# A change to a kernel

A Trainium2 kernel in raw Bass. Each change is traced through the code before it is run; then its result is given, and at the end why.

## The inputs

From the reference program:

~~~python
kernel_name = 'mk_conv_attn_hybrid_d2_conv_nchw256_r4_57004c'
~~~

The reference program's inputs, by name, type and shape:

~~~text
x: float32 [8, 64, 56, 56]
L0_conv_weight: float32 [64, 576]
L1_attn_Wq: float32 [64, 64]
L1_attn_bq: float32 [64]
L1_attn_Wk: float32 [64, 64]
L1_attn_bk: float32 [64]
L1_attn_Wv: float32 [64, 64]
L1_attn_bv: float32 [64]
L1_ffn_gate_w: float32 [64, 16]
L1_ffn_gate_b: float32 [16]
L1_ffn_w1: float32 [16, 64, 128]
L1_ffn_w2: float32 [16, 64, 128]
L1_ffn_w3: float32 [16, 128, 64]
~~~

## The kernel

This version passes the check below. Parts that the changes do not touch are left out, as marked.

~~~python
import concourse.bass as bass
from concourse import mybir
from contextlib import ExitStack
f32 = mybir.dt.float32
f32r = mybir.dt.float32r
i32 = mybir.dt.int32
u32 = mybir.dt.uint32
ALU = mybir.AluOpType
ACT = mybir.ActivationFunctionType
AX = mybir.AxisListType
BATCHES, CHANNELS, SIDE = 8, 64, 56
TOKENS = SIDE * SIDE
ROWS = 8
CHUNK = ROWS * SIDE
CHUNKS = TOKENS // CHUNK
ALL = BATCHES * CHUNKS
TILE = 112
PER = CHUNK // TILE
TILES = TOKENS // TILE
# ... lines 20 to 22 left out
EXPERTS, HIDDEN, TOP = 16, 128, 2
SLOTS = 128
SORTED_MOST = TOP * TOKENS // SLOTS + EXPERTS - 1
SLICE = -(-SORTED_MOST // CHUNKS)
PAIRS = SLICE // 2
# ... lines 28 to 30 left out
ALL_PAIRS = PAIRS * (CHUNKS - 1) + LAST_PAIRS
FX_PARTS = ((0, 3), (3, PAIRS))
OCOLS = CHANNELS + 1
GN_EPS, LN_EPS = 1e-5, 1e-5
ONE = 1
ROWS_MOVED = 16 * TOP * PER
# ... lines 37 to 58 stand in the diff
KEY_TILES = -(-TOKENS // 128)
GIVING = TILES - KEY_TILES
OWN = PER - GIVING
# ... lines 62 to 67 stand in the diff
    engine.wait_ge(sem, value)
    engine.nop(nofuse=True)
def moved(count, parity):
    return (count + 1 - parity) // 2 * ROWS_MOVED
class Link:
    def __init__(self, engine, sem, start):
        self.engine, self.sem, self.start, self.count = engine, sem, start, 0
    def __call__(self, instruction, apart=False):
        instruction.then_inc(self.sem, 1)
        self.count += 1
        (wait_apart if apart else type(self.engine).wait_ge)(self.engine, self.sem, ONE + self.start + self.count)
class At:
    def __init__(self, u, c):
        self.u, self.c, self.static = u, c, isinstance(c, int)
# ... lines 82 to 94 stand in the diff
    def scatters(self):
        return [CHUNKS * (self.u - 1) + c for c in SCATTERS[self.c]] if 0 <= self.u - 1 < BATCHES else []
# ... lines 97 to 105 stand in the diff
        ends = self.n == ALL + LAG["experts"] - 1
        return [At(*divmod(n, CHUNKS)) for n in range(self.n - 1, self.n + ends) if ALL <= n < ALL + LAG["experts"]]
    def combined_before(self):
        return sum(len(At(*divmod(n, CHUNKS)).combines()) for n in range(self.n))
    def batch(self, stage):
        return (self.n - LAG[stage]) // CHUNKS
    def pair_count(self):
        return LAST_PAIRS if self.static and self.chunk("experts") == CHUNKS - 1 else PAIRS
    def pairs_before(self):
        index = self.index("experts")
        return index // CHUNKS * ALL_PAIRS + index % CHUNKS * PAIRS
    def chunk(self, stage):
        return self.index(stage) - CHUNKS * self.batch(stage)
# ... lines 119 to 121 left out
def expert_steps(at):
# ... lines 123 to 126 left out
    here = [k for k, (mine, _) in enumerate(pairs) if mine.n == at.n]
    if here and here[-1] == len(pairs) - 1:
        here += [len(pairs) + k for k in range(3)]
    for place, k in enumerate(here):
# ... lines 131 to 137 left out
def build(nc, x, conv_w, wq, bq, wk, bk, wv, bv, gate_w, gate_b, w1, w2, w3, out):
    def scratch(name, shape):
        return nc.dram_tensor(name, shape, f32, kind="Internal").ap()
    sorted_x = [scratch(f"sorted_x{p}", (2 * ALL_PAIRS * SLOTS, 2 * CHANNELS)) for p in range(2)]
    sorted_y = [scratch(f"sorted_y{p}", (2 * ALL_PAIRS * SLOTS, CHANNELS)) for p in range(2)]
# ... lines 143 to 146 left out
    with ctx:
        def sb(name, shape, dt=f32):
            return ctx.enter_context(nc.sbuf_tensor(name, shape, dt))
# ... lines 150 to 153 left out
        before = sb("before", [TILE, TILE])
# ... lines 155 to 177 left out
        gn_mean, gn_d, gn_q, gn_e, gn_var, gn_rstd, gn_bias = [
            sb(f"gn_{n}", [128, 1]) for n in ("mean", "d", "q", "e", "var", "rstd", "bias")]
        xh = sb("xh", [128, ROWS + 1, SIDE])
# ... lines 181 to 188 stand in the diff
        ln2_c = sb("ln2_c", [TILE, PER, CHANNELS])
        ln_q = sb("ln_q", [TILE, PER, CHANNELS])
        xn = sb("xn", [TILE, PER, 2, CHANNELS], f32r)
# ... lines 192 to 199 stand in the diff
        z_s = sb("z_s", [128, CHUNK])
        row_inv = sb("row_inv", [TILE, PER])
        t_now = sb("t_now", [TILE, PER, CHANNELS])
        xn2 = sb("xn2", [TILE, TILES, 2, CHANNELS], f32r)
# ... lines 204 to 210 left out
        gates = sb("gates", [TILE, 4, 2, TILES])
# ... lines 212 to 226 left out
        slot = sb("slot", [TILE, 4, TOP, TILES], u32)
        fx = sb("fx", [SLOTS, SLICE, 2, CHANNELS])
# ... lines 229 to 237 left out
        got = [[sb(f"got{p}_{m}", [TILE, PER, CHANNELS]) for m in range(TOP)] for p in range(2)]
# ... lines 239 to 245 left out
        ps_y = pb("ps_y", [128, 512])
        ps_z = pb("ps_z", [128, 512])
        started = ctx.enter_context(nc.semaphore("started"))
# ... lines 249 to 261 stand in the diff
        block = ctx.enter_context(nc.Block())
        def cols(c):
# ... lines 264 to 269 stand in the diff
            k = key_tiles(p)
# ... lines 271 to 281 left out
        def _(sp):
# ... lines 283 to 308 left out
            def load_slice(at, part):
                nxt = At(at.next_u, at.next_c) if at.static else None
                active, b, c, count = (at.active("experts"), at.batch("experts"), at.chunk("experts") + 1, PAIRS) \
# ... lines 312 to 384 left out
        def _(pool):
# ... lines 386 to 429 left out
            for p in range(2):
                for c in range(CHUNKS):
                    many = min(SLICE, 2 * ALL_PAIRS - c * SLICE)
                    for half in range(2):
                        g.dma_start(sorted_x[p][c * SLICE * SLOTS:(c * SLICE + many) * SLOTS, half * CHANNELS:(half + 1) * CHANNELS]
# ... lines 435 to 442 stand in the diff
                wait_apart(pool, s["r_xn_ready"], ONE + m + 1)
# ... lines 444 to 486 stand in the diff
            iterations(pool, body)
        @block.scalar
        def _(act):
            a = nc.scalar
            act.wait_ge(started, 1)
            def normed(at):
                n = at.index("pre")
                act.wait_ge(s["gn_scale_ready"], ONE + at.batch("pre") + 1)
                act.wait_ge(s["xh_in"], ONE + (n + 1) * 64)
                act.wait_ge(s["conv_done"], ONE + n)
                parts = [(slice(64 * half, 64 * half + 64), halo(at, half)) for half in range(2)] \
                    if at.c in (0, CHUNKS - 1) else [(slice(0, 128), slice(0, ROWS + 1))]
                for here, rows in parts:
# ... lines 500 to 514 stand in the diff
                n = at.index("pre")
                act.wait_ge(s["xt_done"], ONE + n + 1)
# ... lines 517 to 519 left out
            def turned2(at):
                r = at.index("post")
                act.wait_ge(s["r_t_done"], ONE + r + 1)
                act.wait_ge(s["logit_done"], ONE + r)
                a.activation(xn2T[:], ps_y[:, 0:CHUNK], ACT.Copy).then_inc(s["r_t_ready"], 1)
            def gate_exp(at):
                r = at.index("post")
                act.wait_ge(s["gate_d_ready"], ONE + r + 1)
# ... lines 528 to 533 left out
            def expert(at, name, pair):
                f = at.pairs_before() + pair
                if name == "fx":
                    act.wait_ge(s["fx_t_done"], ONE + f + 1)
                    act.wait_ge(s["h_done"], ONE + f)
                    a.activation(fxT[:], ps_z[:, 0:2 * SLOTS], ACT.Copy).then_inc(s["fxT_ready"], 1)
                elif name == "hidden":
                    act.wait_ge(s["h_done"], ONE + f + 1)
                    act.wait_ge(s["hid_ready"], ONE + f)
                    a.activation(th[:], (ps_x if at.attends else ps_s[f % 2])[:].rearrange("p (t m h) -> p t m h", t=2, m=2)[:, :, 0, :],
                                 ACT.Tanh, scale=0.5).then_inc(s["th_ready"], 1)
                elif name == "turn":
                    act.wait_ge(s["ht_done"], ONE + f + 1)
                    act.wait_ge(s["y_done"], ONE + f)
                    a.activation(hidT[:], (ps_z if at.attends else ps_m[0])[:, 0:2 * SLOTS], ACT.Copy).then_inc(s["ht_ready"], 1)
                elif name == "down":
                    act.wait_ge(s["y_done"], ONE + f + 1)
                    if pair == 0:
                        act.wait_ge(s[f"fy_out{at.index('experts') % 2}"], ONE + at.index("experts") // 2 * 16)
# ... lines 553 to 567 stand in the diff
                for i in range(KEY_TILES):
                    if at.attends:
                        act.wait_ge(s["s_done"], ONE + at.n * KEY_TILES + (i + 1))
                        a.activation(prob[(at.n * KEY_TILES + i) % PROBS][:], ps_s[(at.n * KEY_TILES + i) % 2][:, 0:CHUNK], ACT.Exp).then_inc(s["p_ready"], 1)
                    if i == Z_AFTER and at.active("post"):
                        act.wait_ge(s["pv_done"], ONE + (at.index("post") + 1) * KEY_TILES)
                        act.wait_ge(s["outp_done"], ONE + at.index("post"))
                        a.activation(z_s[:], ps_o[:, 0:CHUNK], ACT.Copy).then_inc(s["z_ready"], 1)
# ... lines 576 to 578 left out
                    for place, k in at.combines():
                        if i == COMBINED_AT[place]:
                            combined(k)
# ... lines 582 to 593 stand in the diff
        def _(dve):
# ... lines 595 to 614 left out
            v.tensor_scalar(qk_hi[:], ps_y[:, 0:128], 0.125, None, ALU.mult).then_inc(s["qk_hi_ready"], 1)
            dve.wait_ge(s["qk_hi_ready"], ONE + 1)
            v.scalar_tensor_tensor(out=qk_lo[:], in0=ps_y[:, 0:128], scalar=0.125, in1=qk_hi[:].bitcast(f32),
                                   op0=ALU.mult, op1=ALU.subtract).then_inc(s["qk_ready"], 1)
            def expert_weights(pair):
                dve.wait_ge(s["w12_in"], ONE + (pair + 1) * 4 * 16)
                for m, raw in enumerate((th, up)):
                    hi, lo = [part[:, bass.ds(pair * 2, 2), m * HIDDEN:(m + 1) * HIDDEN] for part in w12]
                    v.tensor_copy(hi, raw[:]).then_inc(s["w12_link"], 1)
                    dve.wait_ge(s["w12_link"], ONE + pair * 2 + m + 1)
# ... lines 625 to 639 stand in the diff
                    dve.wait_ge(s["image_in"], ONE + CHUNKS * 32)
                    for c in range(CHUNKS):
                        v.bn_stats(gn_stats[:, c, :], first_image[c]).then_inc(s["stats_done"], 1)
                else:
                    dve.wait_ge(s["x_st_in"], ONE + (n - CHUNKS + 1) * 32)
                    v.bn_stats(gn_stats[:, bass.ds(at.c, 1), :].rearrange("p a b -> p (a b)"), x_st[:]).then_inc(s["stats_done"], 1)
# ... lines 646 to 652 left out
            def deviation(b):
# ... lines 654 to 659 left out
            def scale(b):
                link = Link(dve, s["gn_link"], b * 4 + 3)
                dve.wait_ge(s["gn_var_done"], ONE + b + 1)
                v.tensor_scalar(gn_var[:], ps_y[:, 1:2], GN_EPS, None, ALU.add).then_inc(s["gn_var_ready"], 1)
                dve.wait_ge(s["gn_rstd_ready"], ONE + b + 1)
                link(v.tensor_tensor(gn_q[:], gn_mean[:], gn_rstd[:], ALU.mult))
                v.tensor_scalar(gn_bias[:], gn_q[:], -1.0, None, ALU.mult).then_inc(s["gn_scale_ready"], 1)
            def border(at):
                n = at.index("pre")
                if at.c in (0, CHUNKS - 1):
                    dve.wait_ge(s["conv_done"], ONE + n)
                    edge = xg[0:64, 0:1, :] if at.c == 0 else xg[64:128, ROWS:ROWS + 1, :]
                    v.memset(edge, 0.0).then_inc(s["border_ready"], 1)
            def conv(at):
                n = at.index("pre")
                dve.wait_ge(s["conv_done"], ONE + n + 1)
# ... lines 676 to 685 stand in the diff
                dve.wait_ge(s["ln_rstd"], ONE + n + 1)
                if at.c < CHUNKS - 1:
                    parts = [(slice(0, PER), v_s[p][0:TILE, tiles(at.c), KEYS])]
                else:
                    parts = [(slice(0, OWN), v_s[p][0:TILE, KEY_TILES - OWN:KEY_TILES, KEYS]),
                             (slice(OWN, PER), v_give[:, :, KEYS])]
                    dve.wait_ge(s["given"], ONE + at.batch("pre") * (TILE // GIVEN) * 16)
# ... lines 693 to 696 left out
                dve.wait_ge(s["xt_done"], ONE + n)
# ... lines 698 to 700 left out
                for here, token in parts:
                    last = v.tensor_tensor(xn[:, here, 1, KEYS], token, xn[:, here, 0, KEYS].bitcast(f32), ALU.subtract)
# ... lines 703 to 709 stand in the diff
            def reduces(n, which):
                for m in which:
                    dve.wait_ge(s["max_done"], ONE + n * TILES + (m + 1))
                    v.tensor_reduce(max_part[:, m % PER, m // PER:m // PER + 1],
                                    ps_m[m % 2][0:TILE, 0:CHUNK], AX.X, ALU.max).then_inc(s["max_red"], 1)
            def max_total(n):
                dve.wait_ge(s["max_red"], ONE + (n + 1) * TILES)
                dve.wait_ge(s["shiftT_done"], ONE + n)
                v.tensor_reduce(max_neg[:], max_part[:], AX.X, ALU.max, negate=True).then_inc(s["maxneg_ready"], 1)
            def attended(at):
# ... lines 720 to 739 stand in the diff
                    dve.wait_ge(s[f"scattered{(r - CHUNKS) % 2}"], ((r - CHUNKS) // 2 + 1) * ROWS_MOVED)
                dve.wait_ge(s["r_rstd"], ONE + r + 1)
                link = Link(dve, s["xn2_link"], r * 2)
                hi, lo = [xn2[:, tiles(at.chunk("post")), part, :] for part in range(2)]
                link(v.tensor_tensor(ln2_c[:], ln2_c[:], ln2_s[:, 3, :].unsqueeze(2).to_broadcast([TILE, PER, CHANNELS]),
# ... lines 745 to 752 stand in the diff
                                gate_bb[:].unsqueeze(1).to_broadcast([TILE, PER, EXPERTS]), ALU.add)\
                    .then_inc(s["logit_used"], 1)
                wait_apart(dve, s["logit_used"], ONE + r + 1)
# ... lines 756 to 765 stand in the diff
                                           expert_f[:].unsqueeze(1).to_broadcast([TILE, PER, EXPERTS]),
                                           top_f[:, :, m:m + 1].to_broadcast([TILE, PER, EXPERTS]), ALU.is_equal)
                link(last)
            def gates_of(at):
                r, b, here = at.index("post"), at.batch("post"), tiles(at.chunk("post"))
                link = Link(dve, s["gates_link"], r * 2)
                dve.wait_ge(s["gate_e_ready"], ONE + r + 1)
# ... lines 773 to 777 left out
            def route_pick(b):
                dve.wait_ge(s["gate_ready"], ONE + (b + 1) * CHUNKS)
                v.tensor_tensor(picks[:], pick1[:], pick2[:], ALU.add).then_inc(s["picks_ready"], 1)
            def route_total(b, link):
                dve.wait_ge(s["total_done"], ONE + b + 1)
                v.tensor_copy(flat3(in_tile), ps_y[0:TILE, 0:EXPERTS * TILES]).then_inc(s["total_ready"], 1)
                dve.wait_ge(s["total_ready"], ONE + b + 1)
            def route_rank(b, link):
                link(v.tensor_tensor_scan(flat3(upto), not_first[:], flat3(in_tile), 0.0, ALU.mult, ALU.add))
                link(v.tensor_scalar(total_i[:], upto[:, :, TILES - 1], float(SLOTS - 1), None, ALU.add))
                link(v.tensor_tensor(upto[:], upto[:], in_tile[:], ALU.subtract))
                dve.wait_ge(s["rank_done"], ONE + b + 1)
                v.tensor_tensor(flat3(upto), flat3(upto), ps_y[0:TILE, 0:EXPERTS * TILES], ALU.add).then_inc(s["rank_ready"], 1)
                dve.wait_ge(s["rank_ready"], ONE + b + 1)
            def route_runs(b, link):
                shift = SLOTS.bit_length() - 1
                link(v.tensor_scalar(total_i[:], total_i[:], shift, shift, ALU.arith_shift_right, ALU.arith_shift_left))
                link(v.tensor_copy(padded[:], total_i[:]))
                link(v.tensor_tensor_scan(run_end[:], ones[:, 0:EXPERTS], padded[:], 0.0, ALU.mult, ALU.add))
                link(v.tensor_tensor(run_start[:], run_end[:], padded[:], ALU.subtract))
            def route_start(b, link):
                link(v.tensor_tensor(upto[:], upto[:], run_start[:].unsqueeze(2).to_broadcast([TILE, EXPERTS, TILES]), ALU.add))
            def route_slot(b, link, m):
                link(v.tensor_tensor(picks[:], (pick1, pick2)[m][:], upto[:], ALU.mult))
                link(v.tensor_reduce(slot_f[:, m, :], picks[:].rearrange("p e t -> p t e"), AX.X, ALU.add))
            def route_slots(b, link):
                v.tensor_copy(slot[:, b % 4, :, :], slot_f[:]).then_inc(s["slots_ready"], 1)
                dve.wait_ge(s["slots_ready"], ONE + b + 1)
            def route_experts(b, link, part):
                share = SORTED_TILES // 5
                these = slice(part * share, (part + 1) * share)
                ended = flat3(picks)[:, 0:share * EXPERTS].rearrange("p (j e) -> p j e", e=EXPERTS)
                link(v.tensor_tensor(ended, run_end[:].unsqueeze(1).to_broadcast([TILE, share, EXPERTS]),
                                     tile_f[:, these].unsqueeze(2).to_broadcast([TILE, share, EXPERTS]), ALU.is_le))
                link(v.tensor_reduce(tile_expert_f[:, these], ended, AX.X, ALU.add))
                if part == 4:
                    link(v.tensor_scalar(tile_expert_f[:], tile_expert_f[:], float(EXPERTS - 1), None, ALU.min))
                    link(v.tensor_tensor(digits[:], tile_expert_f[:].rearrange("p (a b) -> p a b", b=SLICE),
                                         digit[:].unsqueeze(1).to_broadcast([TILE, CHUNKS, SLICE]), ALU.mult))
                    for m, (first, last) in enumerate(FX_PARTS):
# ... lines 818 to 827 stand in the diff
                    dve.wait_ge(s["th_ready"], ONE + f + 1)
                    both = (ps_x if at.attends else ps_s[f % 2])[:].rearrange("p (t m h) -> p t m h", t=2, m=2)
                    v.scalar_tensor_tensor(out=up[:], in0=th[:], scalar=1.0, in1=both[:, :, 0, :],
                                           op0=ALU.add, op1=ALU.mult).then_inc(s["f_link"], 1)
                    dve.wait_ge(s["f_link"], ONE + f + 1)
                    dve.wait_ge(s["ht_done"], ONE + f)
                    v.tensor_tensor(hid[:], up[:], both[:, :, 1, :], ALU.mult).then_inc(s["hid_ready"], 1)
            def combine(k):
                b, c = divmod(k, CHUNKS)
                dve.wait_ge(s[f"gathered{k % 2}"], (k // 2 + 1) * ROWS_MOVED)
# ... lines 838 to 840 left out
                for m in range(TOP):
                    last = v.tensor_tensor(got[k % 2][m][:], got[k % 2][m][:], gates[:, b % 4, m, tiles(c)].unsqueeze(2)
                                           .to_broadcast([TILE, PER, CHANNELS]), ALU.mult)
                link(last)
# ... lines 845 to 863 stand in the diff
                        if step == i and name in events and at.active(stage):
# ... lines 865 to 867 left out
                            combine(k)
# ... lines 869 to 889 stand in the diff
            iterations(dve, body)
        @block.tensor
        def _(pe):
# ... lines 893 to 908 left out
            def maxima(n, u, which):
                for m in which:
                    if m == 0:
                        pe.wait_ge(s["qa_ready"], ONE + n + 1)
                    if m >= 2:
                        pe.wait_ge(s["max_red"], ONE + n * TILES + (m - 1))
# ... lines 915 to 917 left out
                    if m == TILES - PER:
# ... lines 919 to 925 stand in the diff
                pe.wait_ge(s["maxneg_ready"], ONE + n + 1)
# ... lines 927 to 930 left out
            def scores(at, i):
# ... lines 932 to 934 left out
                    pe.wait_ge(s["q_ready"], ONE + at.n + 1)
# ... lines 936 to 942 stand in the diff
                         start=False, stop=True).then_inc(s["s_done"], 1)
            def weigh(n, u, first):
                if first == 0:
                    pe.wait_ge(s["z_ready"], ONE + n)
                    pe.wait_ge(s["given"], ONE + (u + 1) * (TILE // GIVEN) * 16)
# ... lines 948 to 961 left out
            def conv(at):
# ... lines 963 to 974 left out
            def tokens(at):
# ... lines 976 to 981 left out
            def turned(at):
# ... lines 983 to 990 left out
            def queries(n, u, c):
                bank_y.take(("q_ready", n + 1))
                pe.wait_ge(s["k_ready"], ONE + n + 1)
                for first, last, keys in keys_of(u % 2, c):
                    t.matmul(ps_y[:, first:last], qk_hi[:], keys, start=True, stop=False)
                    done = t.matmul(ps_y[:, first:last], qk_lo[:], keys, start=False, stop=True)
                done.then_inc(s["q_done"], 1)
            def attended(at):
# ... lines 999 to 1005 left out
            def turned2(at):
# ... lines 1007 to 1012 left out
            def gate(at):
                r = at.index("post")
                bank_y.take(("logit_used", r + 1))
                for j in range(PER):
                    last = t.matmul(ps_y[0:TILE, j * EXPERTS:(j + 1) * EXPERTS], xn2T[:, j * TILE:(j + 1) * TILE],
                                    gate_s[:], start=True, stop=True)
                last.then_inc(s["logit_done"], 1)
# ... lines 1020 to 1025 left out
            def mean(at):
# ... lines 1027 to 1031 left out
            def variance(at):
# ... lines 1033 to 1037 left out
            def route_total(b):
                bank_y.take(("total_ready", b + 1))
                pe.wait_ge(s["picks_ready"], ONE + b + 1)
                t.matmul(ps_y[0:TILE, 0:EXPERTS * TILES], ones[:], flat_picks, start=True, stop=True).then_inc(s["total_done"], 1)
            def route_rank(b):
                bank_y.take(("rank_ready", b + 1))
                t.matmul(ps_y[0:TILE, 0:EXPERTS * TILES], before[:], flat_picks, start=True, stop=True).then_inc(s["rank_done"], 1)
            picked = {}
# ... lines 1046 to 1091 left out
            events = {"conv": conv, "tokens": tokens, "turned": turned,
                      "attended": attended, "turned2": turned2, "gate": gate, "mean": mean,
                      "variance": variance}
            def body(at):
                pre, post = (at.index(n) for n in ("pre", "post"))
# ... lines 1097 to 1108 left out
                routes = at.static and at.c == 0 and at.active("post")
                done = 0
                experts = expert_steps(at)
# ... lines 1112 to 1118 stand in the diff
                    if i % GROUP == 1 and first >= 0 and at.attends:
                        weigh(at.n, at.u, first)
                    if i == 1 and at.active("post"):
                        weigh(at.index("post"), at.batch("post"), LAST_GROUP)
# ... lines 1123 to 1130 stand in the diff
                    for place, k in at.combines():
                        if i == COMBINED_AT[place]:
                            combined(k)
                    for step, name, mine, pair in experts:
                        if step == i:
                            expert(mine, name, pair)
# ... lines 1137 to 1154 stand in the diff
    import numpy as np
    import concourse.bacc as bacc
# ... lines 1157 to 1166 left out
~~~

## The check

Each version is built for the chip and then run in the instruction-level simulator with its race detector on. The run must end, and the outputs must be finite and agree with the reference within bounds. A version can fail by a data race, a semaphore race, a deadlock, NaN or inf, wrong values, a read of memory that it has not written, or a refusal by the build. The simulator fills memory that was never written with NaN and refuses most reads of bytes that still belong to an earlier tile.

## Change 1, to the kernel above

~~~diff
--- before.py
+++ after.py
@@ -37,22 +37,25 @@
 assert SLICE % 2 == 0 and TOKENS % CHUNK == 0 and 0 < LAST_PAIRS <= FX_PARTS[0][1]
 LAG = {"pre": -CHUNKS, "post": 1, "experts": CHUNKS + 4}
 SCATTERS = ((0,), (1, 2, 3), (4, 5, 6), (), (), (), ())
-COMBINES = {5: (0, 1), 6: (2, 3), 7: (4, 5), 8: (6,)}
-COMBINE_AT, COMBINED_AT = (10, 16, 22), (11, 18, 23)
+COMBINES = {5: (0, 1), 6: (2, 3), 8: (4, 5), 9: (6,)}
+COMBINE_AT, COMBINED_AT = (0, 18, 21), (2, 21, 23)
 LATE = ALL + 5
 LAST = LATE + 2 * CHUNKS - 1
-STEPS = [(2, "pre", "normed"),
-         (4, "post", "attended"), (4, "post", "residual"), (4, "post", "norm2"), (4, "pre", "conv"), (4, "pre", "convolved"),
-         (6, "held", "hold"), (7, "pre", "tokens"), (7, "post", "apply2"), (8, "post", "turned2"), (8, "pre", "norm1"),
-         (10, "post", "gate"), (11, "post", "picked"), (12, "post", "gate_exp"), (12, "pre", "apply1"),
-         (13, "post", "gates"), (14, "pre", "turned"), (18, "stats", "stats"),
-         (19, "stats", "mean"), (20, "stats", "deviation"), (21, "stats", "variance"), (22, "stats", "scale")]
+STEPS = [(0, "pre", "normed"), (1, "pre", "conv"), (2, "pre", "convolved"), (3, "pre", "tokens"),
+         (4, "post", "attended"), (4, "post", "residual"), (6, "post", "norm2a"), (7, "post", "norm2b"), (8, "post", "apply2"),
+         (9, "stats", "stats"), (10, "post", "turned2"), (10, "pre", "norm1a"), (11, "post", "gate"), (11, "pre", "norm1b"),
+         (12, "post", "logits"), (13, "stats", "mean"), (13, "stats", "deviation"), (14, "stats", "variance"), (14, "stats", "scale"),
+         (14, "pre", "apply1"), (15, "post", "picked"), (16, "pre", "turned"), (16, "post", "compared"), (16, "post", "gate_exp"),
+         (17, "post", "gates")]
 EXPERT_STEPS = sorted(
-    (at + (0, 4, 8, 13, 17)[g], order, name, g) for g in range(PAIRS) for at, order, name in
-    ((1, 1, "fx"), (3, 3, "hidden"), (3, 4, "gated"), (5, 0, "turn"), (7, 2, "down")))
-NEXT_QUERIES = 0
+    (3 + 4 * g + at, order, name, g) for g in range(PAIRS) for at, order, name in
+    ((0, 1, "fx"), (1, 3, "hidden"), (2, 4, "gated"), (3, 0, "turn"), (4, 2, "down")))
+QUERIES = 3
+TOKS = CHUNKS + 2
 KEYS = slice(1, CHANNELS)
-MAX_FROM, MAX_TO = 2, 22
+MAXIMA = (1, 2, 2, 2) + 15 * (1,) + (2, 2, 2)
+MAXIMA_ROUTING = (2, 2, 2, 2, 1, 2, 1, 1, 1, 2, 1, 1, 1, 2) + 7 * (1,)
+MAX_TO = 22
 GROUP = 4
 Z_AFTER = 2
 PROBS = 7
@@ -62,6 +65,7 @@
 GIVEN = 128 - TILE
 FILLED = GIVING * TILE // GIVEN
 LAST_GROUP = KEY_TILES // GROUP * GROUP - GROUP
+assert sum(MAXIMA) == TILES and sum(MAXIMA_ROUTING) == TILES
 assert 0 < GIVING < PER and FILLED <= KEY_TILES - OWN
 SHIFT = 23
 def wait_apart(engine, sem, value):
@@ -82,13 +86,13 @@
         self.n = CHUNKS * u + c
         self.attends = 0 <= u < BATCHES
         self.ahead = self.attends and not (u == BATCHES - 1 and self.static and c == CHUNKS - 1)
+        self.asks = self.attends and self.n + 2 < ALL
+        self.ask_at = 18 if c else 17
         self.next_u = u + 1 if self.static and c == CHUNKS - 1 else u
         self.next_c = 0 if self.static and c == CHUNKS - 1 else c + 1
     def index(self, stage):
         return min(max(self.n - LAG[stage], 0), ALL)
     def active(self, stage):
-        if stage == "held":
-            return self.attends
         if stage == "stats":
             return 0 <= self.u + 2 < BATCHES
         return 0 <= self.n - LAG[stage] < ALL
@@ -97,9 +101,13 @@
     def combines(self):
         if self.n >= LATE:
             return [(2, ALL - 2 * CHUNKS + self.n - LATE)] if self.n <= LAST else []
-        image, place = (self.u - 3, self.c + CHUNKS) if self.c < 2 else (self.u - 2, self.c)
+        image, place = (self.u - 3, self.c + CHUNKS) if self.c < 3 else (self.u - 2, self.c)
         chunks = COMBINES[place] if place in COMBINES and 0 <= image < BATCHES - 2 else ()
         return [(slot + 2 - len(chunks), CHUNKS * image + c) for slot, c in enumerate(chunks)]
+    def moves(self):
+        out = [("scatter", m, j) for m in self.scatters() for j in range(PER)]
+        back = [("gather", k, j) for _, k in At(*divmod(self.n + 1, CHUNKS)).combines() for j in range(PER)]
+        return out + back if self.c else back + out
     def stores(self):
         if self.attends:
             return [self] if self.active("experts") else []
@@ -181,8 +189,7 @@
         x_now = sb("x_now", [128, CHUNK // 2])
         xg = sb("xg", [128, ROWS + 1, PAD])
         x_conv = sb("x_conv", [128, CHUNK // 2])
-        tok = sb("tok", [TILE, TILES, CHANNELS])
-        tok_held = sb("tok_held", [TILE, PER, CHANNELS])
+        tok = sb("tok", [TILE, TOKS * PER, CHANNELS])
         ln_s = sb("ln_s", [TILE, 4, PER])
         ln2_s = sb("ln2_s", [TILE, 4, PER])
         ln_c = sb("ln_c", [TILE, PER, CHANNELS])
@@ -192,8 +199,8 @@
         k_a = [sb(f"k_a{p}", [128, KEY_TILES * 128], f32r) for p in range(2)]
         v_s = [sb(f"v_s{p}", [128, KEY_TILES, CHANNELS]) for p in range(2)]
         v_give = sb("v_give", [TILE, GIVING, CHANNELS])
-        q_a = sb("q_a", [128, 2, CHUNK], f32r)
-        q_b = sb("q_b", [128, 2, CHUNK], f32r)
+        q_a = sb("q_a", [128, QUERIES, CHUNK], f32r)
+        q_b = sb("q_b", [128, QUERIES, CHUNK], f32r)
         prob = [sb(f"prob{i}", [128, CHUNK]) for i in range(PROBS)]
         max_part = sb("max_part", [TILE, PER, CHUNKS])
         max_neg = sb("max_neg", [TILE, PER])
@@ -249,13 +256,13 @@
         names = """weights_in w12_in w_twice wt_done wt_ready aug_link aug_ready qk_prod_done qk_hi_ready qk_ready consts pool_chain
             w12_link w12_ready image_in w3_in x_st_in stats_done gn_link gn_mean_ready gn_mean_done gn_dev_ready gn_var_done
             gn_var_ready gn_rstd_ready gn_scale_ready xh_in xg_ready border_ready
-            conv_done xconv_ready tt_done tok_ready ln_link ln_var ln_rstd xn_link xn_ready given xt_done
+            conv_done xconv_ready tt_done tok_ready ln_link ln_rstd xn_link xn_ready given xt_done
             q_done q_ready k_ready
             qa_ready max_done max_red maxneg_ready shiftT_done shift_ready s_done p_ready pv_done
             z_ready outp_done o_link o_used t_out_dma
-            ln2_link r_var r_rstd xn2_link r_xn_ready r_t_done r_t_ready logit_done r_link gates_link logit_used gate_d_ready gate_e_ready
+            ln2_link r_rstd xn2_link r_xn_ready r_t_done r_t_ready logit_done r_link gates_link logit_used gate_d_ready gate_e_ready
             gate_ready picks_ready total_done total_ready rank_done rank_ready rt_link slots_ready experts_ready
-            held zeroed scattered0 scattered1 fx_a_in fx_b_in fx_t_done fxT_ready h_done th_ready f_link hid_ready ht_done
+            zeroed scattered0 scattered1 fx_a_in fx_b_in fx_t_done fxT_ready h_done th_ready f_link hid_ready ht_done
             ht_ready y_done fy_ready fy_out0 fy_out1 gathered0 gathered1 tc_in0 tc_in1 c_link c_ready c_t_done out_ready
             stored""".split()
         s = {n: ctx.enter_context(nc.semaphore(n)) for n in names}
@@ -264,6 +271,8 @@
             return bass.ds(c * CHUNK, CHUNK)
         def tiles(c):
             return bass.ds(c * PER, PER)
+        def tokens_of(n):
+            return slice(n % TOKS * PER, (n % TOKS + 1) * PER)
         def key_tiles(p):
             return k_a[p][:].rearrange("p (t k) -> p t k", k=128)
         def keys_of(p, c):
@@ -435,8 +444,15 @@
                                     .rearrange("(t p) c -> p t c", p=SLOTS), fy[0][:, 0:many, :])\
                             .then_inc(s["zeroed"], 16)
             pool.wait_ge(s["zeroed"], 4 * 16 * CHUNKS)
-            def scatter(m):
+            def scatter(m, j):
                 b, c = divmod(m, CHUNKS)
+                if j == 0:
+                    scatter_waits(m, b)
+                for k in range(TOP):
+                    g.indirect_dma_start(
+                        out=sorted_x[b % 2], out_offset=bass.IndirectOffsetOnAxis(ap=slot[:, b % 4, k, c * PER + j:c * PER + j + 1], axis=0),
+                        in_=xn2[:, c * PER + j, :, :].bitcast(f32).rearrange("p a c -> p (a c)"), in_offset=None).then_inc(s[f"scattered{m % 2}"], 16)
+            def scatter_waits(m, b):
                 wait_apart(pool, s["slots_ready"], ONE + b + 1)
                 if m >= 2:
                     wait_apart(pool, s[f"scattered{m % 2}"], m // 2 * ROWS_MOVED)
@@ -444,43 +460,39 @@
                 if b >= 2:
                     wait_apart(pool, s["fx_a_in"], ONE + (b - 1) * CHUNKS * 16)
                     wait_apart(pool, s["fx_b_in"], ONE + (b - 1) * (CHUNKS - 1) * 16)
-                for j in range(c * PER, (c + 1) * PER):
-                    for k in range(TOP):
-                        g.indirect_dma_start(
-                            out=sorted_x[b % 2], out_offset=bass.IndirectOffsetOnAxis(ap=slot[:, b % 4, k, j:j + 1], axis=0),
-                            in_=xn2[:, j, :, :].bitcast(f32).rearrange("p a c -> p (a c)"), in_offset=None).then_inc(s[f"scattered{m % 2}"], 16)
-            def gather(k):
+            def gather(k, j):
                 b, c = divmod(k, CHUNKS)
+                if j == 0:
+                    gather_waits(k, b)
+                tile = c * PER + j
+                for m in range(TOP):
+                    g.indirect_dma_start(
+                        out=got[k % 2][m][:, j, :], out_offset=None, in_=sorted_y[b % 2],
+                        in_offset=bass.IndirectOffsetOnAxis(ap=slot[:, b % 4, m, tile:tile + 1], axis=0)).then_inc(s[f"gathered{k % 2}"], 16)
+            def gather_waits(k, b):
                 for parity in range(2):
                     wait_apart(pool, s[f"fy_out{parity}"], ONE + ((b + 1) * CHUNKS + 1 - parity) // 2 * 16)
                 if k >= 1:
                     wait_apart(pool, s["c_ready"], ONE + k - 1)
                 wait_apart(pool, s["slots_ready"], ONE + b + 1)
-                for j in range(PER):
-                    tile = c * PER + j
-                    for m in range(TOP):
-                        g.indirect_dma_start(
-                            out=got[k % 2][m][:, j, :], out_offset=None, in_=sorted_y[b % 2],
-                            in_offset=bass.IndirectOffsetOnAxis(ap=slot[:, b % 4, m, tile:tile + 1], axis=0)).then_inc(s[f"gathered{k % 2}"], 16)
             def norm1(at):
-                wait_apart(pool, s["ln_var"], ONE + at.index("pre") + 1)
+                wait_apart(pool, s["ln_link"], ONE + (at.index("pre") + 1) * 6)
                 g.tensor_tensor(ln_s[:, 3, :], ln_s[:, 2, :], minus_half[0:TILE, :], ALU.pow).then_inc(s["ln_rstd"], 1)
             def norm2(at):
-                wait_apart(pool, s["r_var"], ONE + at.index("post") + 1)
+                wait_apart(pool, s["ln2_link"], ONE + (at.index("post") + 1) * 6)
                 g.tensor_tensor(ln2_s[:, 3, :], ln2_s[:, 2, :], minus_half[0:TILE, :], ALU.pow).then_inc(s["r_rstd"], 1)
             def body(at):
-                early = at.scatters() if at.c else []
-                early = early[:1] if at.attends else early
-                for m in early:
-                    scatter(m)
-                if at.active("post"):
-                    norm2(at)
-                if at.active("pre"):
-                    norm1(at)
-                for _, k in At(*divmod(at.n + 1, CHUNKS)).combines():
-                    gather(k)
-                for m in at.scatters()[len(early):]:
-                    scatter(m)
+                moves = at.moves()
+                for place in range(max(len(moves), 6)):
+                    if place == 3 and at.active("post"):
+                        norm2(at)
+                    if place == 5 and at.active("pre"):
+                        norm1(at)
+                    for kind, chunk, j in moves[place:place + 1]:
+                        if kind == "scatter":
+                            scatter(chunk, j)
+                        else:
+                            gather(chunk, j)
                 if at.active("stats") and at.static and at.c == CHUNKS - 1:
                     wait_apart(pool, s["gn_var_ready"], ONE + at.u + 3)
                     g.tensor_tensor(gn_rstd[:], gn_var[:], minus_half[:, 0:1], ALU.pow).then_inc(s["gn_rstd_ready"], 1)
@@ -500,15 +512,12 @@
                     last = a.activation(xg[here, rows, 1:1 + SIDE], xh[here, rows, :], ACT.Identity,
                                         bias=gn_bias[here, :], scale=gn_rstd[here, :])
                 last.then_inc(s["xg_ready"], 1)
-            def hold(at):
-                wait_apart(act, s["o_used"], ONE + at.n)
-                a.activation(tok_held[:], tok[:, tiles(at.c), :], ACT.Copy).then_inc(s["held"], 1)
             def tokens(at):
                 n = at.index("pre")
-                if at.attends:
-                    act.wait_ge(s["held"], ONE + at.n + 1)
+                if n >= TOKS:
+                    act.wait_ge(s["o_used"], ONE + n - TOKS + 1)
                 wait_apart(act, s["tt_done"], ONE + n + 1)
-                a.activation(tok[:, tiles(at.c), :].rearrange("p (h j) c -> p h j c", h=2),
+                a.activation(tok[:, tokens_of(n), :].rearrange("p (h j) c -> p h j c", h=2),
                              ps_y[0:TILE, 0:PER * CHANNELS].rearrange("p (j h c) -> p h j c", j=2, h=2), ACT.Copy)\
                     .then_inc(s["tok_ready"], 1)
             def turned(at):
@@ -553,15 +562,15 @@
                     a.activation(fy[at.index("experts") % 2][:, 2 * pair:2 * pair + 2, :],
                                  (ps_x if at.attends else ps_m[1])[:, 0:2 * CHANNELS].rearrange("p (t c) -> p t c", c=CHANNELS),
                                  ACT.Copy, scale=0.5).then_inc(s["fy_ready"], 1)
-            events = {"normed": normed, "hold": hold, "tokens": tokens, "turned": turned,
+            events = {"normed": normed, "tokens": tokens, "turned": turned,
                       "turned2": turned2, "gate_exp": gate_exp}
             def next_queries(n):
                 act.wait_ge(s["q_done"], ONE + n + 1)
-                a.activation(q_a[:, bass.ds(n % 2, 1), :].rearrange("p a c -> p (a c)"), ps_y[:, 0:CHUNK], ACT.Copy)\
+                a.activation(q_a[:, bass.ds(n % QUERIES, 1), :].rearrange("p a c -> p (a c)"), ps_y[:, 0:CHUNK], ACT.Copy)\
                     .then_inc(s["qa_ready"], 1)
             def next_shift(n):
                 wait_apart(act, s["shiftT_done"], ONE + n + 1)
-                a.activation(q_a[0:1, bass.ds(n % 2, 1), :].rearrange("p a c -> p (a c)"), ps_y[0:1, 0:CHUNK], ACT.Copy)\
+                a.activation(q_a[0:1, bass.ds(n % QUERIES, 1), :].rearrange("p a c -> p (a c)"), ps_y[0:1, 0:CHUNK], ACT.Copy)\
                     .then_inc(s["shift_ready"], 1)
             def body(at):
                 experts = expert_steps(at)
@@ -582,12 +591,13 @@
                     for step, name, mine, pair in experts:
                         if step == i:
                             expert(mine, name, pair)
-                    if i == NEXT_QUERIES and at.ahead:
-                        next_queries(at.n + 1)
+                    if i == at.ask_at and at.asks:
+                        next_queries(at.n + 2)
                     if i == SHIFT and at.ahead:
                         next_shift(at.n + 1)
                 if at.u == -1 and at.static and at.c == CHUNKS - 1:
                     next_queries(0)
+                    next_queries(1)
                     next_shift(0)
             iterations(act, body)
         @block.vector
@@ -625,15 +635,15 @@
                     last = v.tensor_tensor(lo, raw[:], hi.bitcast(f32), ALU.subtract)
                 last.then_inc(s["w12_ready"], 1)
                 dve.wait_ge(s["w12_ready"], ONE + pair + 1)
-            def layer_norm(link, source, var_sem, ln_c, ln_s):
+            def centre(link, source, ln_c, ln_s):
                 link(v.tensor_reduce(ln_s[:, 0, :], source, AX.X, ALU.add))
                 link(v.tensor_scalar(ln_s[:, 1, :], ln_s[:, 0, :], 1.0 / CHANNELS, None, ALU.mult))
                 link(v.tensor_tensor(ln_c[:], source, ln_s[:, 1, :].unsqueeze(2).to_broadcast([TILE, PER, CHANNELS]),
                                      ALU.subtract))
+            def spread(link, ln_c, ln_s):
                 link(v.tensor_tensor(ln_q[:], ln_c[:], ln_c[:], ALU.mult))
                 link(v.tensor_reduce(ln_s[:, 1, :], ln_q[:], AX.X, ALU.add))
-                v.tensor_scalar(ln_s[:, 2, :], ln_s[:, 1, :], 1.0 / CHANNELS, LN_EPS, ALU.mult, ALU.add)\
-                    .then_inc(s[var_sem], 1)
+                v.tensor_scalar(ln_s[:, 2, :], ln_s[:, 1, :], 1.0 / CHANNELS, LN_EPS, ALU.mult, ALU.add).then_inc(link.sem, 1)
             def stats(at):
                 n = at.n + 2 * CHUNKS
                 if at.u == -2:
@@ -676,10 +686,12 @@
                 dve.wait_ge(s["tt_done"], ONE + n)
                 v.tensor_tensor(x_conv[:], ps_z[:, 0:CHUNK // 2], x_now[:], ALU.add)\
                     .then_inc(s["xconv_ready"], 1)
-            def norm1(at):
+            def norm1a(at):
                 n = at.index("pre")
                 dve.wait_ge(s["tok_ready"], ONE + n + 1)
-                layer_norm(Link(dve, s["ln_link"], n * 5), tok[:, tiles(at.c), :], "ln_var", ln_c, ln_s)
+                centre(Link(dve, s["ln_link"], n * 6), tok[:, tokens_of(n), :], ln_c, ln_s)
+            def norm1b(at):
+                spread(Link(dve, s["ln_link"], at.index("pre") * 6 + 3), ln_c, ln_s)
             def apply1(at):
                 n, p = at.index("pre"), at.batch("pre") % 2
                 link = Link(dve, s["xn_link"], n * 2)
@@ -703,7 +715,7 @@
                 last.then_inc(s["xn_ready"], 1)
             def next_queries(n):
                 dve.wait_ge(s["qa_ready"], ONE + n + 1)
-                here = bass.ds(n % 2, 1)
+                here = bass.ds(n % QUERIES, 1)
                 flat = lambda ap: ap.rearrange("p a c -> p (a c)")
                 v.tensor_tensor(flat(q_b[:, here, :]), ps_y[:, 0:CHUNK], flat(q_a[:, here, :]).bitcast(f32), ALU.subtract)\
                     .then_inc(s["q_ready"], 1)
@@ -720,20 +732,21 @@
                 r = at.index("post")
                 dve.wait_ge(s["outp_done"], ONE + r + 1)
                 dve.wait_ge(s["t_out_dma"], ONE + r * 16)
-                dve.wait_ge(s["held"], ONE + r + 1)
                 o = ps_y[0:TILE, 0:PER * OCOLS].rearrange("p (t c) -> p t c", c=OCOLS)
                 v.reciprocal(row_inv[:], o[:, :, CHANNELS]).then_inc(s["o_link"], 1)
                 dve.wait_ge(s["o_link"], ONE + r + 1)
                 for j in range(PER):
                     last = v.scalar_tensor_tensor(
                         out=t_now[:, j, :], in0=o[:, j, 0:CHANNELS], scalar=row_inv[:, j:j + 1],
-                        in1=tok_held[:, j, :],
+                        in1=tok[:, r % TOKS * PER + j, :],
                         op0=ALU.mult, op1=ALU.add)
                 last.then_inc(s["o_used"], 1)
-            def norm2(at):
+            def norm2a(at):
                 r = at.index("post")
                 dve.wait_ge(s["o_used"], ONE + r + 1)
-                layer_norm(Link(dve, s["ln2_link"], r * 5), t_now[:], "r_var", ln2_c, ln2_s)
+                centre(Link(dve, s["ln2_link"], r * 6), t_now[:], ln2_c, ln2_s)
+            def norm2b(at):
+                spread(Link(dve, s["ln2_link"], at.index("post") * 6 + 3), ln2_c, ln2_s)
             def apply2(at):
                 r = at.index("post")
                 if r >= CHUNKS:
@@ -745,8 +758,8 @@
                                      ALU.mult))
                 link(v.tensor_copy(hi, ln2_c[:]))
                 v.tensor_tensor(lo, ln2_c[:], hi.bitcast(f32), ALU.subtract).then_inc(s["r_xn_ready"], 1)
-            def gate(at):
-                r, b, here = at.index("post"), at.batch("post"), tiles(at.chunk("post"))
+            def logits(at):
+                r = at.index("post")
                 dve.wait_ge(s["logit_done"], ONE + r + 1)
                 link = Link(dve, s["r_link"], r * 4)
                 v.tensor_tensor(logit[:], ps_y[0:TILE, 0:PER * EXPERTS].rearrange("p (t e) -> p t e", e=EXPERTS),
@@ -756,10 +769,14 @@
                 for j in range(PER):
                     last = v.max(top8[:, j, :], logit[:, j, :])
                 link(last, True)
+            def picked(at):
+                link = Link(dve, s["r_link"], at.index("post") * 4 + 1)
                 for j in range(PER):
                     last = v.max_index(top8_i[:, j, :], top8[:, j, :], logit[:, j, :])
                 v.tensor_tensor(gate_d[:], top8[:, :, 1], top8[:, :, 0], ALU.subtract).then_inc(s["gate_d_ready"], 1)
                 link(last)
+            def compared(at):
+                here, link = tiles(at.chunk("post")), Link(dve, s["r_link"], at.index("post") * 4 + 2)
                 link(v.tensor_copy(top_f[:], top8_i[:, :, 0:TOP]))
                 for m, pick in enumerate((pick1, pick2)):
                     last = v.tensor_tensor(pick[:, :, here].rearrange("p e t -> p t e"),
@@ -818,10 +835,6 @@
                         one = v.tensor_reduce(code_f[:, :, m], digits[:, :, 2 * first:2 * last], AX.X, ALU.add)
                     link(one)
                     v.tensor_copy(codes[:, b % 4, :, :], code_f[:]).then_inc(s["experts_ready"], 1)
-            ROUTE = {14: route_total, 15: route_rank, 16: route_runs, 17: route_start, 18: lambda b, l: route_slot(b, l, 0),
-                     19: lambda b, l: route_slot(b, l, 1),
-                     **{20 + k: (lambda b, l, k=k: route_experts(b, l, k)) for k in range(5)}}
-            route_links = {}
             def expert(at, name, pair):
                 f = at.pairs_before() + pair
                 if name == "gated":
@@ -845,19 +858,22 @@
                 link(v.tensor_tensor(first[:], first[:], second[:], ALU.add))
                 dve.wait_ge(s["c_t_done"], ONE + k)
                 v.tensor_tensor(t_out[:, :, 0:CHANNELS], tc[k % 2][:], first[:], ALU.add).then_inc(s["c_ready"], 1)
-            events = {"normed": border, "convolved": conv, "norm1": norm1,
-                      "apply1": apply1, "residual": attended, "norm2": norm2, "apply2": apply2, "picked": gate,
+            events = {"normed": border, "convolved": conv, "norm1a": norm1a, "norm1b": norm1b,
+                      "apply1": apply1, "residual": attended, "norm2a": norm2a, "norm2b": norm2b, "apply2": apply2,
+                      "logits": logits, "picked": picked, "compared": compared,
                       "gates": gates_of,
                       "stats": stats, "deviation": last_of_image(deviation), "scale": last_of_image(scale)}
             def body(at):
-                routes = at.static and at.c == 0 and at.active("post")
+                routes = at.c == 0 and at.active("post")
                 b = at.batch("post")
+                codes_at = {4: 0, 5: 1, 9: 2, 13: 3, 17: 4} if at.c == 3 and 0 <= at.u - 1 < BATCHES else {}
                 done = 0
+                codes_link = Link(dve, s["rt_link"], (at.u - 1) * 25 + 12)
                 link = Link(dve, s["rt_link"], b * 25)
                 experts = expert_steps(at)
                 for i in range(KEY_TILES):
                     if at.ahead:
-                        reach = max_reach(i)
+                        reach = max_reach(at, i)
                         reduces(at.n + 1, range(done, reach))
                         done = reach
                     for step, stage, name in STEPS:
@@ -869,21 +885,33 @@
                     for step, name, mine, pair in experts:
                         if step == i:
                             expert(mine, name, pair)
+                    if i in codes_at:
+                        route_experts(at.u - 1, codes_link, codes_at[i])
                     if i == 3 and at.u == -1:
                         expert_weights(at.c)
-                    if routes and i == 13:
-                        route_pick(b)
-                    if routes and i == 20:
-                        route_slots(b, link)
-                    if routes and i in ROUTE:
-                        ROUTE[i](b, link)
-                    if i == NEXT_QUERIES and at.ahead:
-                        next_queries(at.n + 1)
+                    if i == at.ask_at + 1 and at.asks:
+                        next_queries(at.n + 2)
                     if i == MAX_TO and at.ahead:
                         max_total(at.n + 1)
-                assert not routes or link.count == 25, link.count
+                    if routes and i == 17:
+                        route_pick(b)
+                    if routes and i == 19:
+                        route_total(b, link)
+                    if routes and i == 20:
+                        route_rank(b, link)
+                    if routes and i == 21:
+                        route_runs(b, link)
+                        route_start(b, link)
+                    if routes and i == 22:
+                        route_slot(b, link, 0)
+                    if routes and i == 23:
+                        route_slot(b, link, 1)
+                    if routes and i == 24:
+                        route_slots(b, link)
+                assert not routes or link.count == 12, link.count
                 if at.u == -1 and at.static and at.c == CHUNKS - 1:
                     next_queries(0)
+                    next_queries(1)
                     reduces(0, range(TILES))
                     max_total(0)
                     expert_weights(CHUNKS)
@@ -919,7 +947,7 @@
                         pe.wait_ge(s["k_ready"], ONE + (u + 1) * CHUNKS)
                     for first, last, keys in keys_of(u % 2, kb):
                         done = t.matmul(ps_m[m % 2][0:TILE, first:last],
-                                        q_a[:, bass.ds(n % 2, 1), j * TILE:(j + 1) * TILE].rearrange("p a c -> p (a c)"),
+                                        q_a[:, bass.ds(n % QUERIES, 1), j * TILE:(j + 1) * TILE].rearrange("p a c -> p (a c)"),
                                         keys, start=True, stop=True)
                     done.then_inc(s["max_done"], 1)
             def shift(n):
@@ -936,7 +964,7 @@
                 t_of = at.n * KEY_TILES + i
                 if t_of >= 2:
                     pe.wait_ge(s["p_ready"], ONE + t_of - 1)
-                keys, now = slice(i * 128, (i + 1) * 128), bass.ds(at.n % 2, 1)
+                keys, now = slice(i * 128, (i + 1) * 128), bass.ds(at.n % QUERIES, 1)
                 t.matmul(ps_s[t_of % 2][:, 0:CHUNK], k_a[p][:, keys], q_a[:, now, :].rearrange("p a c -> p (a c)"),
                          start=True, stop=False)
                 t.matmul(ps_s[t_of % 2][:, 0:CHUNK], k_a[p][:, keys], q_b[:, now, :].rearrange("p a c -> p (a c)"),
@@ -1112,7 +1140,7 @@
                 for i in range(KEY_TILES):
                     if at.attends:
                         scores(at, i)
-                    reach = max_reach(i)
+                    reach = max_reach(at, i)
                     if at.ahead:
                         maxima(at.n + 1, at.next_u, range(done, min(done + 1, reach)))
                     first = i - 1 - GROUP
@@ -1123,8 +1151,8 @@
                     if at.ahead:
                         maxima(at.n + 1, at.next_u, range(min(done + 1, reach), reach))
                         done = reach
-                    if i == NEXT_QUERIES and at.ahead:
-                        queries(at.n + 1, at.next_u, at.next_c)
+                    if i == at.ask_at and at.asks:
+                        queries(at.n + 2, *divmod(at.n + 2, CHUNKS))
                     for step, stage, name in STEPS:
                         if step == i and name in events and at.active(stage):
                             events[name](at)
@@ -1137,18 +1165,19 @@
                     if i == SHIFT and at.ahead:
                         bank_y.take()
                         shift(at.n + 1)
-                    if routes and i == 14:
+                    if routes and i == 19:
                         route_total(at.batch("post"))
-                    if routes and i == 15:
+                    if routes and i == 20:
                         route_rank(at.batch("post"))
                 if at.u == -1 and at.static and at.c == CHUNKS - 1:
                     queries(0, 0, 0)
+                    queries(1, 0, 1)
                     maxima(0, 0, range(TILES))
                     bank_y.take()
                     shift(0)
             iterations(pe, body)
-def max_reach(i):
-    return min(TILES, max(0, -(-(i - MAX_FROM + 1) * TILES // (MAX_TO - MAX_FROM))))
+def max_reach(at, i):
+    return sum((MAXIMA if at.c else MAXIMA_ROUTING)[:i + 1])
 INPUTS = ["x", "L0_conv_weight", "L1_attn_Wq", "L1_attn_bq", "L1_attn_Wk", "L1_attn_bk", "L1_attn_Wv", "L1_attn_bv",
           "L1_ffn_gate_w", "L1_ffn_gate_b", "L1_ffn_w1", "L1_ffn_w2", "L1_ffn_w3"]
 def kernel(**inputs):
~~~

### Trace

1. The hunks in order.
- Constants: `COMBINES` keys 5, 6, 8, 9; `COMBINE_AT`, `STEPS`, `EXPERT_STEPS` retimed; `QUERIES = 3`, `TOKS = 9`, `MAXIMA` tables.
- An assert on the sums.
- `At`: `asks`, `ask_at`; stage "held" dropped; `combines` with `c < 3`; `moves`.
- `tok` becomes a ring of 36 tiles, `tok_held` goes; `q_a`, `q_b` get 3 slots.
- Semaphores `ln_var`, `r_var`, `held` go; `tokens_of` is new.
- Pool: scatter and gather per tile; norms wait on `ln_link`, `ln2_link`; new `body`.
- ACT: `hold` goes, `tokens` waits on `o_used`, queries two ahead.
- DVE: `centre`/`spread`; `gate` split in three; routing at steps 17 to 24; `route_experts` at `c == 3`.
- PE: slot `% QUERIES`, `queries(at.n + 2)`, routes at 19 and 20; `max_reach`.

2. Asserts. `MAXIMA`: 7 + 15 + 6 = 28. `MAXIMA_ROUTING`: 21 + 7 = 28. `TILES` = 28, and both tables finish by step 21, before `MAX_TO` 22. Route links: rank 3, runs 4, start 1, slots 2 + 2 = 12, matching `link.count == 12`. `route_experts` gives 10 + 3 = 13 from start `b * 25 + 12`, ending at 25.

3. Space. `tok` 36 tiles against 28 + 4: +1024 bytes per partition. `q_a`, `q_b`: +1792 each. The growth is 4608 bytes. The total cannot be formed, since allocations are left out.

4. Layer norm counts. Chunk n: `centre` brings `ln_link` to 6n+3, `spread` starts at 6n+3, links twice and adds a bare increment: 6n+6. Pool waits for `(n+1)*6`, which matches. Does the next chunk's `centre` increment stay ordered after that wait? `apply1` waits `ln_rstd >= n+1` before the next `norm1a`, and that increment follows Pool's wait. The same wait orders the `ln_q` and `ln_s` reuse. `norm2b` (7) and `norm1b` (11) share `ln_q`; each links its reduce, so the reads complete first.

5. Token ring. `tokens` for pre index n runs at iteration n−7, step 3, and waits `o_used >= n−8`: the residual of r = n−9, issued at iteration n−8, step 4. That lies earlier, so no cycle forms, and it is the last reader of slot n % 9. For n = 9: `o_used >= 1`, r = 0, slot 0. Is the read in `attended` ordered after the write without `held`? DVE's `norm1a` waited `tok_ready >= r+1` eight iterations before, which closes it.

6. Query slots. ACT writes slot (n+2) % 3 at iteration n, step 17 or 18, last read by scores and maxima of chunk n−1. ACT has waited `s_done` for iteration n tiles, and the Trainium skill ("TensorE: Matmul & The Clock Gate") states that matmuls complete in program order. DVE's `q_b` write follows `qa_ready`, so it inherits that order. `k_ready >= n+3`: at c = 5 chunk n+2 = 7(u+1) was turned at c = 0 of the same u; at c = 6 chunk 7(u+1)+1 was turned at c = 1. Prologue: `queries(0)`, `queries(1)`, then iteration 0 asks 2; the last ask is n = 53 for 55. The `ps_y` handover goes through `bank_y.take`, whose lines are left out.

7. Gate split. `r_link` starts 4r, 4r+1, 4r+2 with 1, 1, 2 links. In `picked`, `gate_d` is rewritten while ACT's `gate_exp` of r−1 might read it; `gates_of(r−1)` waited `gate_e_ready` earlier. `route_pick` waits `gate_ready`, issued at step 17 just ahead of it in the same step.

8. Route timing. `post` active at c = 0 means r = 7u−1, b = u−1. `route_slots` comes at step 24. Pool at c = 0 does gathers first, then `norm2` (place 3), `norm1` (place 5), then the scatter of chunk 7(u−1), which waits `slots_ready`. What if `back` is empty or short? At c = 0, `back` uses `combines()` of c = 1: place 8, image u−3. For u = 1, image is −2, so `back` is empty and `moves` is `[scatter(0, 0..3)]`. Place 0 then calls `scatter(0, 0)`, with `wait_apart(pool, s["slots_ready"], ONE + b + 1)`, b = 0.

9. Following that wait at u = 1, c = 0 (n = 7). `scatters()` returns `[CHUNKS * 0 + 0]`, since 0 <= u−1 < 8. `slots_ready` for b = 0 is incremented only by `route_slots(b, link)` on DVE, under `routes and i == 24`, with `routes` true at c = 0 and `b = at.batch("post")` = (7−1)//7 = 0. So it is issued in this very iteration. Before step 24, DVE runs `apply2` at step 8 for r = 6 with `dve.wait_ge(s["r_rstd"], ONE + r + 1)`, a count of 7. The seventh `r_rstd` increment comes from Pool's `norm2(at)` at place 3 of iteration 7, behind `scatter(0, 0)` at place 0 in Pool's stream. Counts: post is active from n = 1, so iterations 1 to 6 give six increments, for r = 0 to 5. Pool stops at its sequencer wait for `slots_ready`; DVE stops at `r_rstd`; neither wait can be met. The passing body avoided this with `early = at.scatters() if at.c else []`, which put the c = 0 scatter after both norms. The new ordering depends on `back` holding at least six moves, which is true only for u = 3 to 8.

10. Could the initial value release it? `ONE` = 1 is the base on both semaphores, as the same waits in the passing code need: `slots_ready >= 2` requires one increment. `iterations` is left out, but every printed index into Python lists (`prob[...]`, `divmod`) uses `at.n` as an integer, so n = 7 runs this body.

11. Anything earlier than iteration 7? For u <= 0 `moves` is empty (no scatters, image negative), so Pool runs `norm2` then `norm1`, in the DVE order 8 then 14. Steps 4 to 7 found no unordered access in those iterations among printed lines. `normed` now at step 0 waits `gn_scale_ready`, made at step 14 of c = 6 an image earlier. `codes_at` first acts at u = 1, c = 3, after the stop. `expert_steps` has lines left out that rearrange `EXPERT_STEPS`.

12. Later places, briefly. At c = 1, scatters wait `r_xn_ready >= m+2` for chunks long finished. u = 2, c = 0 has the same empty `back` and the same cycle. At c = 3 `route_experts` overwrites `picks` and reads `run_end`, both DVE-linked since c = 0, with PE's reads closed by `rank_done`.

13. Weighing. The cycle at iteration 7 between Pool's `slots_ready` wait and DVE's `r_rstd` wait holds on every schedule. An SBUF overflow from 4608 added bytes, or a race in left-out lines during iterations before 7, is possible but not shown. The forecast is a deadlock at the first scatter of image 0.

Verdict before the run: it deadlocks (chance of passing: 3 in 100).

### Result

The version deadlocked.

~~~text
DeadlockException: Deadlock detected!
simulate(): machine quiescent with 17 timeline(s) still parked — deadlock:
  core 0 I-14886: parked on SemWait { wait: SyncWait { sync_type: semaphore, id: 158, ant_name: Some("r_rstd"), wait_mode: sem_ge_imm, wait_value: Some(8), wait_reg: None }, receive_overhead_ns: 7 }
  core 0 I-2395: parked on SemWait { wait: SyncWait { sync_type: semaphore, id: 176, ant_name: Some("slots_ready"), wait_mode: sem_ge_imm, wait_value: Some(2), wait_reg: None }, receive_overhead_ns: 8 }
  core 0 I-26135: parked on SemWait { wait: SyncWait { sync_type: semaphore, id: 145, ant_name: Some("max_red"), wait_mode: sem_ge_imm, wait_value: Some(240), wait_reg: None }, receive_overhead_ns: 29 }
[cut]
~~~

## Trying a fix

Step 9 found it: Pool parks at `slots_ready` 2, DVE at `r_rstd` 8; `max_red` 240 is TensorE downstream. Another instance: at c = 5, `gather(3, 0)` awaits step 18's combine before `norm1`, needed at step 14. Both norms must precede such waits.

~~~diff
--- before.py
+++ after.py
@@ -484,8 +484,9 @@
             def body(at):
                 moves = at.moves()
+                room = len(moves) if at.c else len(moves) - PER * len(at.scatters())
                 for place in range(max(len(moves), 6)):
-                    if place == 3 and at.active("post"):
+                    if place == min(3, room) and at.active("post"):
                         norm2(at)
-                    if place == 5 and at.active("pre"):
+                    if place == min(4, room) and at.active("pre"):
                         norm1(at)
                     for kind, chunk, j in moves[place:place + 1]:
~~~

At c = 0, `room` counts only gathers, so both norms precede the scatter even when no gather exists. At c = 5, `norm1` precedes `gather(3, 0)`, whose second combine stands at step 18. No count or allocation changes. The remaining risk is a fault after iteration 7: the consumers of `experts_ready`, moved to c = 3, and the PSUM bank handovers rest on left-out lines. Passing is likelier than not. Chance of passing: 66 in 100.

The patched version passed the check.

The pass confirms that the cycle at n = 7 is gone; on a chip the patched version was not run. The patch cures it: `room` holds both norms ahead of the c = 0 scatter. `norm1` moves one place earlier on fuller lists, a slightly altered interleave. The move of `norm1` from place 5 to 4, made for c = 5, was not tested alone, and its reading of DVE's combine at step 18 rests on left-out lines 865 to 867.

## Why change 1 failed

The rule comes from the code: Pool's stream cannot wait on a DVE result ahead of a norm that DVE needs first. The passing kernel's `early = at.scatters() if at.c else []` and gathers after both norms protected this. The same rule likely condemns the original place 5 at c = 5, though no run reached it. A chip would hang too: the Trainium skill ("Debugging Trainium Hangs") names unsatisfiable semaphore waits as a cause.

The trace in hindsight. Step 9 decided it, naming both parked waits. It holds one false count: "`back` holding at least six moves". `norm1` at place 5 is issued before that place's move, so five suffice; the range u = 3 to 8 stands. The trace did not follow the gathers at c = 5, where `gather_waits` sits at place 4, ahead of `norm1`.

Steps 6 (`bank_y.take`), 10 (`iterations`) and 11 (`expert_steps`) rested on left-out lines, and step 3 could not total the space. The build succeeded, which settles the 4608 added bytes, and the failing run reached iteration 7 with no earlier report. The repeat of the cycle at u = 2 in step 12 was not reached by that run; `room` covers it, and the patched version ran to the end.

To carry over. When a change builds an engine's instruction order from lists whose length varies by iteration and places other work at fixed positions in it, trace each length that the list takes, the empty one included. Check that no wait lands ahead of an increment that its producer needs first.
